# Decoder layer: top-k masked attention, context attention and gated low-rank experts

A Trainium2 kernel in raw Bass, and a series of changes to it. Each change is traced through the code, then its result is given.

schedule() builds one list of steps, and every engine walks that list once per trip n, running the steps for which it has a handler. A step's lag sets its batch to n + lag, so several batches are in flight, and a step whose batch lies outside 0 to 15 is skipped. TensorE writes small results into two PSUM banks that BANK hands out in turn; the dictionary taken records which count must be reached before a bank is used again. VectorE and ScalarE empty the banks and, with GpSimd, do the normalisation, top-k, rotation and three-part bf16 splits, while SP moves data by DMA. Semaphores with counts computed from the batch are what order the engines.

## The inputs

The reference program's inputs, by name, type and shape:

~~~text
x: float32 [16, 256, 256]
ctx_1024: float32 [16, 256, 256]
L0_attn_wq_w: float32 [256, 256]
L0_attn_wq_b: float32 [256]
L0_attn_wk_w: float32 [256, 256]
L0_attn_wk_b: float32 [256]
L0_attn_wv_w: float32 [256, 256]
L0_attn_wv_b: float32 [256]
L0_attn_wo_w: float32 [256, 256]
L0_attn_wo_b: float32 [256]
L0_attn_wqi_w: float32 [256, 64]
L0_attn_wqi_b: float32 [64]
L0_attn_wki_w: float32 [256, 64]
L0_attn_wki_b: float32 [64]
L0_ffn_Wg: float32 [256, 8]
L0_ffn_A: float32 [8, 256, 16]
L0_ffn_B: float32 [8, 16, 256]
~~~

## The kernel

This version passes the check below. Parts that the changes do not touch are left out, as marked.

~~~python
from contextlib import ExitStack
import concourse.bass as bass
from concourse import mybir
F32 = mybir.dt.float32
BF16 = mybir.dt.bfloat16
U32 = mybir.dt.uint32
ALU = mybir.AluOpType
ACT = mybir.ActivationFunctionType
AX = mybir.AxisListType
BATCH, SEQ, DIM = 16, 256, 256
HEADS, DH = 16, 16
IDX, TOPK, ASSOC = 64, 64, 128
EXPERTS, RANK = 8, 16
P = 128
TT = SEQ // P
HALVES = DIM // P
UNITS = HEADS // 2
GROUPS = HEADS // 4
PARTS = 3
PROD = 6 * DH
MROW = PROD
CROW = PROD + PARTS
ROWS = {1: CROW, 2: CROW + 4 * PARTS}
WIDTH = {1: 512, 2: 384}
NEG = -1.0e30
EPS = 1e-5
SCALE = DH ** -0.5
Q_RUNS = ((0, 3, 0), (3, 2, 0), (5, 1, 0))
K_RUNS = ((0, 1, 0), (1, 1, 0), (2, 1, 0), (3, 1, 1), (4, 1, 1), (5, 1, 2))
RUNS = {"q1": Q_RUNS, "q2": Q_RUNS, "k1": K_RUNS, "k2": K_RUNS}
def schedule():
    A = [[[], [], []] for _ in range(UNITS)]
    B = [[[], [], []] for _ in range(UNITS)]
    A[0][0] += [("load_x", 1), ("misc_carry", None)]
    A[0][2] += [("values", 2, 3, -4)]
    A[1][0] += [("m_turn", 1, 1, -1), ("stack_read", "k2", -2)]
    A[1][1] += [("o_turn", 2, 0, -4)]
    A[1][2] += [("ln_stats", 1, 1), ("ctx_values", -2)]
    A[2][0] += [("m_load", 1, 1, -1)]
    A[2][1] += [("o_turn", 2, 1, -4)]
    A[2][2] += [("values", 1, 0, -1), ("ln_apply", 1, 1), ("x_residual", -4)]
    A[3][0] += [("q2_turn", -2), ("load_ctx", -1)]
    A[3][2] += [("m_split", 2, 0, -3), ("ln_stats", 3, -4), ("split_rest", "q2", -2), ("split_low", "q2", -2)]
    A[4][1] += [("xn_turn", 1, 1)]
    A[4][2] += [("values", 1, 1, -1), ("ln_apply", 3, -4), ("x_bias", 0)]
    A[5][0] += [("m_turn", 2, 0, -3), ("stack_write", "q2", -2)]
    A[5][1] += [("project", "q1", 1)]
    A[6][0] += [("m_load", 2, 0, -3), ("stack_read", "q2", -2)]
    A[6][1] += [("xn_turn", 3, -4)]
    A[6][2] += [("values", 1, 2, -1), ("split_low", "q1", 1)]
    A[7][0] += [("project", "k1", 1), ("split_rest", "k1", 1), ("hold", -3)]
    A[7][1] += [("experts_in", -4)]
    A[7][2] += [("m_split", 2, 1, -3), ("gate", -4)]
    B[0][0] += [("stack_write", "q1", 1)]
    B[0][1] += [("mask_turn", 0)]
    B[0][2] += [("values", 1, 3, -1), ("gate_weights", -4), ("split_low", "k1", 1)]
    B[1][0] += [("m_turn", 2, 1, -3)]
    B[1][1] += [("idx_project", 1)]
    B[1][2] += [("rotate_k", -1)]
    B[2][0] += [("m_load", 2, 1, -3), ("stack_read", "q1", 1), ("o_turn", 1, 0, -1)]
    B[2][1] += [("o_turn", 1, 1, -1)]
    B[2][2] += [("values", 2, 0, -3)]
    B[3][0] += [("stack_write", "k1", 1), ("idx_scores", 1)]
    B[3][1] += [("h_turn", -4)]
    B[3][2] += [("m_split", 1, 0, 0)]
    B[4][0] += [("o_features", -1)]
    B[4][1] += [("k2_turn", -1)]
    B[4][2] += [("values", 2, 1, -3), ("split_rest", "k2", -1), ("split_low", "k2", -1)]
    B[5][0] += [("out_proj", -1)]
    B[5][1] += [("m_turn", 1, 0, 0), ("stack_read", "k1", 1)]
    B[5][2] += [("ln_stats", 2, -1)]
    B[6][0] += [("m_load", 1, 0, 0), ("experts_out", -4), ("stack_write", "k2", -1)]
    B[6][1] += [("project_v", 1)]
    B[6][2] += [("values", 2, 2, -3)]
    B[7][2] += [("m_split", 1, 1, 0), ("ln_apply", 2, -1), ("rotate_q", -1)]
    for r, (slots, u, lag) in enumerate([(B, 3, 1), (B, 4, 1), (B, 7, 1)] + [(A, u, 0) for u in (0, 1, 3, 4, 5)]):
        slots[u][2].insert(0, ("topk", r, lag))
    A[5][2].insert(0, ("split_rest", "q1", 1))
    steps = []
    for u in range(UNITS):
        steps += A[u][0] + [("scores", 1, u, -1)] + A[u][1] + [("maxima", 2, u, -3)]
        steps += A[u][2]
    for u in range(UNITS):
        steps += B[u][0] + [("scores", 2, u, -3)] + B[u][1] + [("maxima", 1, u, 0)] + B[u][2]
    return steps
SCHEDULE = schedule()
USES_MISC = ("m_turn", "xn_turn", "project", "project_v", "idx_project", "idx_scores", "mask_turn", "o_turn",
             "o_features", "out_proj", "k2_turn", "q2_turn", "experts_in", "h_turn", "experts_out")
BANK = {s[:-1]: i % 2 for i, s in enumerate(s for s in SCHEDULE if s[0] in USES_MISC)}
LAGS = [s[-1] for s in SCHEDULE if s[-1] is not None]
FIRST = -max(LAGS)
LAST = BATCH - 1 - min(LAGS)
LOOP = 1 - min(LAGS)
TRIPS = (BATCH - max(LAGS) - LOOP) // 2
def decoder_layer(nc, x, ctx_in_dram, wq, wk, wv, wo, wi, bqk, bv, bo, bi, wgh, wb, rope_q, rope_k,
                  count_q, count_k, out):
    with ExitStack() as stack:
        def sb(name, shape, dt=F32):
            return stack.enter_context(nc.sbuf_tensor(name, shape, dt))
        def ps(name, shape, dt=F32):
            return stack.enter_context(nc.psum_tensor(name, shape, dt))
        def sem(name):
            return stack.enter_context(nc.semaphore(name))
        wq_sb, wk_sb, wv_sb, wo_sb = (sb(n, [P, HALVES, DIM]) for n in ("wq_sb", "wk_sb", "wv_sb", "wo_sb"))
        wi_sb = sb("wi_sb", [P, HALVES, 2 * IDX])
        wgh_sb = sb("wgh_sb", [P, HALVES, EXPERTS * RANK + EXPERTS])
        wb_sb = sb("wb_sb", [P, DIM])
        bqk_sb = sb("bqk_sb", [P, 4])
        bi_sb = sb("bi_sb", [IDX, 2])
        bv_sb, bo_sb = sb("bv_sb", [P, DIM]), sb("bo_sb", [P, DIM])
        rq_sb, rk_sb = sb("rq_sb", [P, 2, TT, DIM]), sb("rk_sb", [P, 2, TT, DIM])
        ident, ident_b = sb("ident", [P, P]), sb("ident_b", [P, P], BF16)
        causal_kq, causal_qk = sb("causal_kq", [P, 2, P], BF16), sb("causal_qk", [P, 2, P], BF16)
        eps_t, mhalf, one_t = (sb(n, [P, TT]) for n in ("eps_t", "mhalf", "one_t"))
        held_back = sb("held_back", [P, 1])
        eid = sb("eid", [P, EXPERTS])
        stk = {t: [sb(f"{t}_stack{i}", [P, HEADS, SEQ], BF16) for i in range(2)] for t in RUNS}
        parts = {t: sb(f"{t}_parts", [P, HALVES, PARTS, SEQ], BF16) for t in RUNS}
        rest = {t: sb(f"{t}_rest", [P, HALVES, SEQ]) for t in RUNS}
        vals = {a: [sb(f"vals{a}_{i}", [P, TT, HEADS, 32]) for i in range(2)] for a in (1, 2)}
        x_in = [sb(f"x_in{i}", [P, TT, DIM]) for i in range(2)]
        xb = [sb(f"xb{i}", [P, TT, DIM]) for i in range(2)]
        x1 = [sb(f"x1_{i}", [P, TT, DIM]) for i in range(2)]
        x1_held = [sb(f"x1_held{i}", [P, TT, DIM]) for i in range(2)]
        x2, y = sb("x2", [P, TT, DIM]), sb("y", [P, TT, DIM])
        xn = {i: sb(f"xn{i}", [P, TT, DIM]) for i in (1, 2, 3)}
        xnT = {i: sb(f"xnT{i}", [P, HALVES, SEQ]) for i in (1, 3)}
        ctx_t = sb("ctx_t", [P, TT, DIM])
        rot_a, rot_b = {}, {}
        for t in ("q2", "k2"):
            rot_a[t], rot_b[t] = sb(f"rot_a_{t}", [P, TT, DIM]), sb(f"rot_b_{t}", [P, TT, DIM])
        rotated = {t: sb(f"rotated_{t}", [P, TT, DIM]) for t in ("q2", "k2")}
        stats = {i: sb(f"stats{i}", [P, TT, 6]) for i in (1, 2, 3)}
        mv = {i: sb(f"mv{i}", [P, TT, 2]) for i in (1, 2, 3)}
# ... lines 135 to 160 left out
        scr = {t: nc.dram_tensor(f"scr_{t}", [HALVES, PARTS, P, SEQ], BF16).ap() for t in RUNS}
        m_scr = {a: [nc.dram_tensor(f"m_scr{a}_{g}", [PARTS * 8, SEQ], BF16).ap() for g in range(2)] for a in (1, 2)}
        loaded_early, loaded_late = sem("loaded_early"), sem("loaded_late")
        zeroed, consts = sem("zeroed"), sem("consts")
        x_loaded, ctx_loaded = sem("x_loaded"), sem("ctx_loaded")
        sp_ready = sem("sp_ready")
# ... lines 167 to 201 left out
        x2_done = sem("x2_done")
        ra_done = {t: sem(f"ra_done_{t}") for t in ("q2", "k2")}
        rb_done = {t: sem(f"rb_done_{t}") for t in ("q2", "k2")}
        rot_done = {t: sem(f"rot_done_{t}") for t in ("q2", "k2")}
        gh_raw, gh_done = sem("gh_raw"), sem("gh_done")
        g_max = sem("g_max")
# ... lines 208 to 210 left out
        G_STEPS = 9
        def count(per, b, k):
            return min(b * per + k, BATCH * per) if isinstance(b, int) else b * per + k
        def some(per, b, k):
            return not isinstance(b, int) or b * per + k > 0
        def first(b):
            return isinstance(b, int) and b == 0
        def iterate(eng, handlers):
            def iteration(n, parity):
                for name, *args, lag in SCHEDULE:
                    if name not in handlers:
                        continue
                    if lag is None:
                        handlers[name](n)
                        continue
                    b = n + lag
                    if not (isinstance(b, int) and not 0 <= b < BATCH):
                        handlers[name](b, (parity + lag) % 2, *args)
            for n in range(FIRST, LOOP):
                iteration(n, n % 2)
# ... lines 231 to 235 left out
        def misc_of(*step):
            return misc_banks[BANK[step]]
        def st_of(a, h):
            return st[(h + 1) % 3 if a == 1 else h % 3]
        tok = "(t p) d -> p t d"
        by_half = "(f p) n -> p f n"
        EARLY = [(wq_sb[:], wq.rearrange(by_half, p=P)), (bqk_sb[:], bqk), (wk_sb[:], wk.rearrange(by_half, p=P)),
                 (wi_sb[:], wi.rearrange(by_half, p=P)), (bi_sb[:], bi), (wv_sb[:], wv.rearrange(by_half, p=P)),
                 (bv_sb[:], bv.partition_broadcast(P))]
        LATE = [(stk["k1"][i][MROW:CROW], count_k[0:PARTS]) for i in range(2)]
# ... lines 246 to 249 left out
        for i in range(2):
            LATE += [(stk["q2"][i][CROW:ROWS[2]], count_q), (stk["k2"][i][MROW:ROWS[2]], count_k)]
        block = stack.enter_context(nc.Block())
        @block.sync
        def _(sp):
# ... lines 255 to 267 left out
            def load_ctx(b, par):
                if some(1, b - 1, 1):
                    sp.wait_ge(rot_done["k2"], count(1, b - 1, 1))
                if some(1, b - 1, 1):
                    sp.wait_ge(v_done[2], count(1, b - 1, 1))
                sp.sem_inc(sp_ready, 1)
                sp.dma_start(ctx_t[:], ctx_in_dram[b].rearrange(tok, p=P)).then_inc(ctx_loaded, 16)
            def stack_write(b, par, t):
                if some(16 * len(RUNS[t]), b, 0):
                    sp.wait_ge(stk_done[t], count(16 * len(RUNS[t]), b, 0))
                sp.wait_ge(low_done[t], count(2, b, 2))
                for f in range(HALVES):
                    sp.dma_start(scr[t][f].rearrange("r p s -> p r s"), parts[t][:, f]).then_inc(scr_done[t], 16)
            def stack_read(b, par, t):
                a = int(t[1])
                if some(UNITS, b - 1, 0):
                    sp.wait_ge(st_ready[a], count(HEADS, b - 1, 0))
                sp.wait_ge(scr_done[t], count(16 * HALVES, b, 16 * HALVES))
                rows = scr[t].rearrange("f r (d g) s -> f (r d) (g s)", d=DH)
                for blk, n, part in RUNS[t]:
                    dst = stk[t][par][blk * DH:(blk + n) * DH].rearrange("p (f g) s -> p f (g s)", f=HALVES)
                    sp.dma_start(dst, rows[:, part * DH:(part + n) * DH].rearrange("f r s -> r f s"))\
                      .then_inc(stk_done[t], 16)
            def m_turn(b, par, a, g):
                sp.wait_ge(m_out[a], count(2, b, g + 1))
                sp.dma_start(m_scr[a][g], m_rows[a][g][:]).then_inc(m_written[a][g], 16)
            def m_load(b, par, a, g):
                sp.wait_ge(m_written[a][g], count(16, b, 16))
                sp.dma_start(stk[f"q{a}"][par][MROW:MROW + PARTS, 8 * g:8 * g + 8, :],
                             m_scr[a][g].rearrange("(r h) s -> r h s", r=PARTS)).then_inc(m_done[a][g], 16)
            def hold(b, par):
                if some(2, b - 1, 0):
                    sp.wait_ge(x2_done, count(1, b - 1, 0))
                sp.wait_ge(x1_done, count(1, b, 1))
                sp.dma_start(x1_held[par][:], x1[par][:]).then_inc(held, 16)
            def experts_out(b, par):
                sp.wait_ge(y_done, count(1, b, 1))
                sp.sem_inc(sp_ready, 1)
                sp.dma_start(out[b].rearrange(tok, p=P), y[:]).then_inc(stored, 16)
            iterate(sp, dict(load_x=load_x, load_ctx=load_ctx, stack_write=stack_write, stack_read=stack_read,
                             m_turn=m_turn, m_load=m_load, hold=hold, experts_out=experts_out))
            sp.wait_ge(stored, 16 * BATCH)
            for t in RUNS:
                sp.wait_ge(scr_done[t], 16 * HALVES * BATCH)
            for a in (1, 2):
                for g in range(2):
                    sp.wait_ge(m_written[a][g], 16 * BATCH)
        @block.gpsimd
        def _(pool):
            for t in (ident, ident_b, causal_kq, causal_qk):
                pool.memset(t[:], 0.0).then_inc(zeroed, 1)
            pool.memset(eps_t[:], EPS)
            pool.memset(mhalf[:], -0.5)
            pool.memset(one_t[:], 1.0)
            for e in range(EXPERTS):
                pool.memset(eid[:, e:e + 1], float(e))
            pool.wait_ge(zeroed, 4)
            for t in (ident, ident_b):
                pool.affine_select(out=t[:], in_=t[:], compare_op=ALU.not_equal, fill=1.0, base=0,
                                   pattern=[[-1, P]], channel_multiplier=1)
            pool.affine_select(out=causal_kq[:], in_=causal_kq[:], compare_op=ALU.is_ge, fill=NEG, base=0,
                               pattern=[[0, 2], [1, P]], channel_multiplier=-1)
            pool.affine_select(out=causal_qk[:], in_=causal_qk[:], compare_op=ALU.is_ge, fill=NEG, base=0,
                               pattern=[[0, 2], [-1, P]], channel_multiplier=1).then_inc(consts, 1)
            for v in (*vals[1], *vals[2]):
                ins = pool.memset(v[:], 1.0)
            ins.then_inc(consts, 1)
            pool.wait_ge(consts, 2)
            def ln_stats(b, par, i):
                if some(1, b, 0):
                    pool.wait_ge(ln_done[i], count(1, b, 0))
                pool.wait_ge(ln_mv[i], count(1, b, 1))
                pool.tensor_tensor(var_eps[i][:], mv[i][:, :, 1], eps_t[:], ALU.add).then_inc(ln_rstd[i], 1)
                pool.wait_ge(ln_rstd[i], count(2, b, 1))
                pool.tensor_tensor(rstd[i][:], var_eps[i][:], mhalf[:], ALU.pow).then_inc(ln_rstd[i], 1)
            def x_bias(b, par):
                if some(1, b - 2, 1):
                    pool.wait_ge(x1_done, count(1, b - 2, 1))
                if first(b):
                    pool.wait_ge(loaded_late, 16 * len(LATE))
                pool.wait_ge(x_loaded, count(16, b, 16))
                pool.tensor_tensor(xb[par][:], x_in[par][:], bo_sb[:].unsqueeze(1).broadcast_to([P, TT, DIM]),
                                   ALU.add).then_inc(xb_done, 1)
            def split_low(b, par, t):
                if some(16 * HALVES, b, 0):
                    pool.wait_ge(scr_done[t], count(16 * HALVES, b, 0))
                pool.wait_ge(rest_done[t], count(1, b, 1))
                pool.tensor_tensor(parts[t][:, :, 1, :], rest[t][:],
                                   one_t[:].unsqueeze(2).broadcast_to([P, HALVES, SEQ]), ALU.mult).then_inc(low_done[t], 1)
                pool.wait_ge(low_done[t], count(2, b, 1))
                pool.tensor_tensor(parts[t][:, :, 2, :], rest[t][:], parts[t][:, :, 1, :], ALU.subtract)\
                    .then_inc(low_done[t], 1)
            def m_split(b, par, a, g):
                src, dst = neg_max[a][:, :, 8 * g:8 * g + 8], m_parts[a][g]
                one = one_t[:].unsqueeze(2).broadcast_to([P, TT, 8])
                if some(2, b - 1, g + 1):
                    pool.wait_ge(m_raw[a], count(2, b - 1, g + 1))
                pool.wait_ge(mx_done[a], count(HEADS, b, 8 * g + 8))
                pool.tensor_tensor(dst[:, :, 0:8], src, one, ALU.mult).then_inc(m_step[a], 1)
                pool.wait_ge(m_step[a], count(8, b, 4 * g + 1))
                pool.tensor_tensor(m_rest[a][:], src, dst[:, :, 0:8], ALU.subtract).then_inc(m_step[a], 1)
                pool.wait_ge(m_step[a], count(8, b, 4 * g + 2))
                pool.tensor_tensor(dst[:, :, 8:16], m_rest[a][:], one, ALU.mult).then_inc(m_step[a], 1)
                pool.wait_ge(m_step[a], count(8, b, 4 * g + 3))
                pool.tensor_tensor(dst[:, :, 16:24], m_rest[a][:], dst[:, :, 8:16], ALU.subtract)\
                    .then_inc(m_step[a], 1)
            def x_residual(b, par):
                pool.wait_ge(held, count(16, b, 16))
                if some(1, b - 1, 1):
                    pool.wait_ge(y_done, count(1, b - 1, 1))
                pool.wait_ge(o_done[2], count(2, b, 2))
                pool.tensor_tensor(x2[:], x1_held[par][:], o[2][:], ALU.add).then_inc(x2_done, 1)
            def swapped(t, src, table):
                s = src[:].rearrange("p t (i e) -> p t i e", e=2)
                d = rot_b[t][:].rearrange("p t (i e) -> p t i e", e=2)
                w = table[:, 1].rearrange("p t (i e) -> p t i e", e=2)
                pool.tensor_tensor(d[:, :, :, 0], s[:, :, :, 1], w[:, :, :, 0], ALU.mult)
                pool.tensor_tensor(d[:, :, :, 1], s[:, :, :, 0], w[:, :, :, 1], ALU.mult).then_inc(rb_done[t], 1)
            def rotation_sum(t):
                lie = "p t (f g d) -> p (t f) g d"
                pool.tensor_tensor(rotated[t][:].rearrange("p t (f d g) -> p (t f) g d", f=HALVES, d=DH),
                                   rot_a[t][:].rearrange(lie, f=HALVES, d=DH),
                                   rot_b[t][:].rearrange(lie, f=HALVES, d=DH), ALU.add).then_inc(rot_done[t], 1)
            def rotate_k(b, par):
                pool.wait_ge(ctx_loaded, count(16, b, 16))
                pool.tensor_tensor(rot_a["k2"][:], ctx_t[:], rk_sb[:, 0], ALU.mult).then_inc(ra_done["k2"], 1)
                swapped("k2", ctx_t, rk_sb)
                if some(1, b, 0):
                    pool.wait_ge(raw_ready["k2"], count(1, b, 0))
                pool.wait_ge(ra_done["k2"], count(1, b, 1))
                pool.wait_ge(rb_done["k2"], count(1, b, 1))
                rotation_sum("k2")
            def rotate_q(b, par):
                pool.wait_ge(ln_done[2], count(1, b, 1))
                pool.tensor_tensor(rot_a["q2"][:], xn[2][:], rq_sb[:, 0], ALU.mult).then_inc(ra_done["q2"], 1)
                swapped("q2", xn[2], rq_sb)
                if some(1, b, 0):
                    pool.wait_ge(raw_ready["q2"], count(1, b, 0))
                pool.wait_ge(ra_done["q2"], count(1, b, 1))
                pool.wait_ge(rb_done["q2"], count(1, b, 1))
                rotation_sum("q2")
            iterate(pool, dict(ln_stats=ln_stats, x_bias=x_bias, m_split=m_split, x_residual=x_residual, split_low=split_low, rotate_k=rotate_k,
                               rotate_q=rotate_q))
        @block.scalar
        def _(act):
            act.wait_ge(consts, 2)
            def scores(b, par, a, u):
                if u >= 4:
# ... lines 416 to 421 left out
                for h in range(2 * u, 2 * u + 2):
                    act.wait_ge(st_ready[a], count(HEADS, b, h + 1))
                    act.activation(expo[u % 4][:, h % 2, 0:WIDTH[a]], st_of(a, h)[:, 0:WIDTH[a]], ACT.Exp, scale=SCALE)\
                       .then_inc(exp_done[a], 1)
            def values(b, par, a, g):
                act.wait_ge(pv_ready[a], count(GROUPS, b, g + 1))
                act.activation(oT[a][:, g, :], pv[:, g % 2, :], ACT.Copy).then_inc(pv_done[a], 1)
            def m_turn(b, par, a, g):
                misc = misc_of("m_turn", a, g)
                if some(16, b, 0):
                    act.wait_ge(m_written[a][g], count(16, b, 0))
                act.wait_ge(m_raw[a], count(2, b, g + 1))
                act.activation(m_rows[a][g][:], misc[0:PARTS * 8, 0:P].bitcast(BF16), ACT.Copy).then_inc(m_out[a], 1)
            def xn_turn(b, par, i):
                misc = misc_of("xn_turn", i)
                act.wait_ge(turned[i], count(1, b, 1))
                act.activation(xnT[i][:].rearrange("p f s -> p (f s)"), misc[:], ACT.Copy).then_inc(turned_out[i], 1)
            def high(b, t):
                misc = misc_of("project", t) if t[1] == "1" else misc_of(t + "_turn")
                if some(16 * HALVES, b, 0):
                    act.wait_ge(scr_done[t], count(16 * HALVES, b, 0))
                if first(b) and t == "q1":
                    act.wait_ge(loaded_early, 16 * len(EARLY))
                act.wait_ge(raw_ready[t], count(1, b, 1))
                for f in range(HALVES):
                    src = misc[:, f * SEQ:(f + 1) * SEQ]
                    if t[1] == "1":
                        c = f + (2 if t == "k1" else 0)
                        i = act.activation(parts[t][:, f, 0, :], src, ACT.Identity, bias=bqk_sb[:, c:c + 1])
                    else:
                        i = act.activation(parts[t][:, f, 0, :], src, ACT.Copy)
                i.then_inc(high_done[t], 1)
            def idx_project(b, par):
                misc = misc_of("idx_project")
                act.wait_ge(ip_raw, count(1, b, 1))
                act.activation(idxT[:, 0:SEQ], misc[0:IDX, 0:SEQ], ACT.Identity, bias=bi_sb[:, 0:1])
                act.activation(idxT[:, SEQ:SEQ + ASSOC], misc[0:IDX, SEQ:SEQ + ASSOC], ACT.Identity,
                               bias=bi_sb[:, 1:2]).then_inc(ip_done, 1)
            def idx_scores(b, par):
                misc = misc_of("idx_scores")
                if some(1, b, 0):
                    act.wait_ge(mask_done, count(1, b, 0))
                act.wait_ge(is_raw, count(1, b, 1))
                act.activation(work[:].rearrange("p t k -> p (t k)"), misc[:, 0:TT * ASSOC], ACT.Relu)\
                   .then_inc(is_done, 1)
            def mask_turn(b, par):
                misc = misc_of("mask_turn")
                act.wait_ge(maskT_raw, count(1, b, 1))
                act.activation(maskT[:], misc[:, 0:P].bitcast(BF16), ACT.Copy).then_inc(maskT_done, 1)
            def o_features(b, par):
                misc = misc_of("o_features")
                act.wait_ge(of_raw, count(1, b, 1))
                act.activation(o1T[:].rearrange("p f s -> p (f s)"), misc[:], ACT.Copy).then_inc(of_done, 1)
            def ctx_values(b, par):
                if some(GROUPS, b - 1, 0):
                    act.wait_ge(pv_ready[2], count(GROUPS, b - 1, 0))
                act.wait_ge(ctx_loaded, count(16, b, 16))
                for t in range(TT):
                    i = act.activation(vals[2][par][:, t, :, 0:DH], ctx_t[:, t, :].rearrange("p (h d) -> p h d", d=DH),
                                       ACT.Copy)
                i.then_inc(v_done[2], 1)
            def gate(b, par):
                act.wait_ge(g_step, count(G_STEPS, b, 2))
                act.activation(gexp[:], gap[:], ACT.Exp).then_inc(g_exp, 1)
            def experts_in(b, par):
                misc = misc_of("experts_in")
                if some(G_STEPS, b, 0):
                    act.wait_ge(g_step, count(G_STEPS, b, 0))
                act.wait_ge(gh_raw, count(1, b, 1))
                src = misc[:, 0:TT * 136].rearrange("p (t c) -> p t c", t=TT)
                act.activation(hid[:], src[:, :, 0:P], ACT.Copy)
                act.activation(logits[:], src[:, :, P:P + EXPERTS], ACT.Copy).then_inc(gh_done, 1)
            def h_turn(b, par):
                misc = misc_of("h_turn")
                act.wait_ge(ht_raw, count(1, b, 1))
                act.activation(hT[:], misc[:, 0:SEQ], ACT.Copy).then_inc(ht_done, 1)
            iterate(act, dict(scores=scores, values=values, m_turn=m_turn, xn_turn=xn_turn,
                              project=lambda b, par, t: high(b, t), k2_turn=lambda b, par: high(b, "k2"),
                              q2_turn=lambda b, par: high(b, "q2"), idx_project=idx_project, idx_scores=idx_scores,
                              mask_turn=mask_turn, o_features=o_features, ctx_values=ctx_values, gate=gate,
                              experts_in=experts_in, h_turn=h_turn))
        @block.vector
        def _(dve):
            LN_IN = {1: lambda par: x_in[par], 2: lambda par: x1[par], 3: lambda par: x2}
# ... lines 506 to 516 left out
            def topk(b, par, r):
# ... lines 518 to 527 left out
                if r == 7:
# ... lines 529 to 534 left out
                    dve.tensor_scalar(mask[:], work[:], 0.0, NEG, ALU.is_ge, ALU.mult).then_inc(mask_done, 1)
            def ln_stats(b, par, i):
                src = LN_IN[i](par)
                if i == 1:
                    dve.wait_ge(x_loaded, count(16, b, 16))
                if i == 2:
                    dve.wait_ge(x1_done, count(1, b, 1))
                if i == 3:
                    dve.wait_ge(x2_done, count(1, b, 1))
                if some(2, b, 0):
                    dve.wait_ge(ln_rstd[i], count(2, b, 0))
                for t in range(TT):
                    ins = dve.bn_stats(stats[i][:, t, :], src[:, t, :])
                ins.then_inc(ln_bn, 1)
                dve.wait_ge(ln_bn, 1)
                dve.sem_clear(ln_bn)
                for t in range(TT):
                    ins = dve.bn_aggr(mv[i][:, t, :], stats[i][:, t, :])
                ins.then_inc(ln_mv[i], 1)
            def ln_apply(b, par, i):
                src = LN_IN[i](par)
                if i in turned:
                    if some(1, b, 0):
                        dve.wait_ge(turned[i], count(1, b, 0))
                else:
                    if some(1, b, 0):
                        dve.wait_ge(rot_done["q2"], count(1, b, 0))
                dve.wait_ge(ln_mv[i], count(1, b, 1))
                dve.wait_ge(ln_rstd[i], count(2, b, 2))
# ... lines 564 to 566 left out
                ins.then_inc(ln_done[i], 1)
            def split_rest(b, par, t):
                misc = misc_of("project", t) if t[1] == "1" else misc_of(t + "_turn")
                if some(2, b, 0):
                    dve.wait_ge(low_done[t], count(2, b, 0))
                if first(b) and t == "q1":
                    dve.wait_ge(loaded_early, 16 * len(EARLY))
                    dve.wait_ge(consts, 2)
                dve.wait_ge(raw_ready[t], count(1, b, 1))
                dve.wait_ge(high_done[t], count(1, b, 1))
                if t[1] == "1":
                    for f in range(HALVES):
                        c = f + (2 if t == "k1" else 0)
                        i = dve.scalar_tensor_tensor(out=rest[t][:, f, :], in0=misc[:, f * SEQ:(f + 1) * SEQ],
                                                     scalar=bqk_sb[:, c:c + 1], in1=parts[t][:, f, 0, :],
# ... lines 582 to 586 left out
            def project_v(b, par):
                misc = misc_of("project_v")
                if some(GROUPS, b - 1, 0):
                    dve.wait_ge(pv_ready[1], count(GROUPS, b - 1, 0))
                dve.wait_ge(v_raw, count(1, b, 1))
                for t in range(TT):
                    i = dve.tensor_tensor(vals[1][par][:, t, :, 0:DH],
                                          misc[:, t * DIM:(t + 1) * DIM].rearrange("p (h d) -> p h d", d=DH),
                                          bv_sb[:].rearrange("p (h d) -> p h d", d=DH), ALU.add)
                i.then_inc(v_done[1], 1)
# ... lines 597 to 607 left out
            def out_proj(b, par):
                misc = misc_of("out_proj")
                if some(16, b - 1, 0):
                    dve.wait_ge(held, count(16, b - 1, 0))
                dve.wait_ge(xb_done, count(1, b, 1))
                dve.wait_ge(wo_raw, count(1, b, 1))
                dve.tensor_tensor(x1[par][:], misc[:].rearrange("p (t d) -> p t d", t=TT), xb[par][:], ALU.add)\
                   .then_inc(x1_done, 1)
            def gate(b, par):
                dve.wait_ge(gh_done, count(1, b, 1))
                dve.memset(held_back[:], 0.0)
# ... lines 619 to 628 left out
                dve.tensor_copy(top_f[:], top_i[:, :, 0:2]).then_inc(g_step, 1)
            def gate_weights(b, par):
                dve.wait_ge(g_exp, count(1, b, 1))
                dve.tensor_scalar(gden[:], gexp[:], 1.0, None, ALU.add).then_inc(g_step, 1)
# ... lines 633 to 652 left out
            def experts_out(b, par):
                misc = misc_of("experts_out")
                if some(16, b, 0):
                    dve.wait_ge(stored, count(16, b, 0))
                dve.wait_ge(fo_raw, count(1, b, 1))
                dve.tensor_tensor(y[:], misc[:].rearrange("p (t d) -> p t d", t=TT), x2[:], ALU.add)\
                   .then_inc(y_done, 1)
            iterate(dve, dict(maxima=maxima, topk=topk, ln_stats=ln_stats, ln_apply=ln_apply,
                              split_rest=split_rest,
                              project_v=project_v, o_turn=o_turn, out_proj=out_proj, gate=gate,
                              gate_weights=gate_weights, experts_out=experts_out))
        @block.tensor
        def _(pe):
            pe.wait_ge(consts, 1)
            taken = {}
            def misc_carry(n):
                if not isinstance(n, int) or n == LOOP + 2 * TRIPS:
                    taken[misc_of("project_v").name] = (v_done[1], count(1, n, 1))
                    taken[misc_of("experts_out").name] = (y_done, count(1, n - 5, 1))
            def two_diagonals(tile):
                return tile[:].rearrange("p (t c) -> p t c", t=2)[:, :, 0:P]
# ... lines 674 to 699 left out
            def maxima(b, par, a, u):
# ... lines 701 to 710 left out
                for h in range(2 * u, 2 * u + 2):
# ... lines 712 to 727 left out
                    i.then_inc(mx_ready[a], 1)
            def values(b, par, a, g):
                if g == 0:
                    pe.wait_ge(v_done[a], count(1, b, 1))
# ... lines 732 to 745 left out
                i.then_inc(pv_ready[a], 1)
            def m_turn(b, par, a, g):
                misc = misc_of("m_turn", a, g)
                if misc.name in taken:
                    pe.wait_ge(*taken[misc.name])
                pe.wait_ge(m_step[a], count(8, b, 4 * g + 4))
                for t in range(TT):
                    i = pe.transpose(misc[:, 0:P].bitcast(BF16)[0:PARTS * 8, t * P:(t + 1) * P], m_parts[a][g][:, t, :], ident_b[:])
                i.then_inc(m_raw[a], 1)
                taken[misc.name] = (m_out[a], count(2, b, g + 1))
            def turn(misc, src):
                for f in range(HALVES):
                    for t in range(TT):
                        i = pe.transpose(misc[:, f * SEQ + t * P:f * SEQ + (t + 1) * P],
                                         src[:, t, f * P:(f + 1) * P], ident[:])
                return i
            def xn_turn(b, par, i):
                misc = misc_of("xn_turn", i)
                if misc.name in taken:
                    pe.wait_ge(*taken[misc.name])
                pe.wait_ge(ln_done[i], count(1, b, 1))
                turn(misc, xn[i]).then_inc(turned[i], 1)
                taken[misc.name] = (turned_out[i], count(1, b, 1))
            def project(b, par, t):
                misc = misc_of("project", t)
                w = wq_sb if t == "q1" else wk_sb
                if misc.name in taken:
                    pe.wait_ge(*taken[misc.name])
                if first(b) and t == "q1":
                    pe.wait_ge(loaded_early, 16 * len(EARLY))
                pe.wait_ge(turned_out[1], count(1, b, 1))
# ... lines 777 to 782 left out
            def project_v(b, par):
                misc = misc_of("project_v")
                if misc.name in taken:
                    pe.wait_ge(*taken[misc.name])
                for t in range(TT):
                    for c in range(HALVES):
                        i = pe.matmul(misc[:, t * DIM:(t + 1) * DIM], xnT[1][:, c, t * P:(t + 1) * P], wv_sb[:, c, :],
                                      start=(c == 0), stop=(c == 1))
                i.then_inc(v_raw, 1)
                taken[misc.name] = (v_done[1], count(1, b, 1))
            def idx_project(b, par):
                misc = misc_of("idx_project")
                if misc.name in taken:
                    pe.wait_ge(*taken[misc.name])
                for k, n in ((0, SEQ), (1, ASSOC)):
                    for c in range(HALVES):
                        i = pe.matmul(misc[0:IDX, k * SEQ:k * SEQ + n], wi_sb[:, c, k * IDX:(k + 1) * IDX],
                                      xnT[1][:, c, 0:n], start=(c == 0), stop=(c == 1))
                i.then_inc(ip_raw, 1)
                taken[misc.name] = (ip_done, count(1, b, 1))
            def idx_scores(b, par):
                misc = misc_of("idx_scores")
                if misc.name in taken:
                    pe.wait_ge(*taken[misc.name])
                pe.wait_ge(ip_done, count(1, b, 1))
                for t in range(TT):
                    i = pe.matmul(misc[:, t * ASSOC:(t + 1) * ASSOC], idxT[:, t * P:(t + 1) * P],
                                  idxT[:, SEQ:SEQ + ASSOC], start=True, stop=True)
                i.then_inc(is_raw, 1)
                taken[misc.name] = (is_done, count(1, b, 1))
            def mask_turn(b, par):
                misc = misc_of("mask_turn")
                if misc.name in taken:
                    pe.wait_ge(*taken[misc.name])
                pe.wait_ge(mask_done, count(1, b, 1))
                for t in range(TT):
                    i = pe.transpose(misc[:, 0:P].bitcast(BF16)[:, t * P:(t + 1) * P], mask[:, t, :], ident_b[:])
                i.then_inc(maskT_raw, 1)
                taken[misc.name] = (maskT_done, count(1, b, 1))
            def o_turn(b, par, a, t):
                misc = misc_of("o_turn", a, t)
                if misc.name in taken:
                    pe.wait_ge(*taken[misc.name])
                pe.wait_ge(pv_done[a], count(GROUPS, b, GROUPS))
                for g in range(GROUPS):
                    i = pe.transpose(misc[:, g * P:(g + 1) * P], oT[a][:, g, t * P:(t + 1) * P], ident[:])
                i.then_inc(o_raw[a], 1)
                taken[misc.name] = (o_done[a], count(2, b, t + 1))
            def o_features(b, par):
                misc = misc_of("o_features")
                if misc.name in taken:
                    pe.wait_ge(*taken[misc.name])
                pe.wait_ge(o_done[1], count(2, b, 2))
                turn(misc, o[1]).then_inc(of_raw, 1)
                taken[misc.name] = (of_done, count(1, b, 1))
# ... lines 838 to 848 left out
            def rotated_turn(b, t):
                misc = misc_of(t + "_turn")
                if misc.name in taken:
                    pe.wait_ge(*taken[misc.name])
                pe.wait_ge(rot_done[t], count(1, b, 1))
                turn(misc, rotated[t]).then_inc(raw_ready[t], 1)
                taken[misc.name] = (rest_done[t], count(1, b, 1))
            def experts_in(b, par):
                misc = misc_of("experts_in")
                if misc.name in taken:
                    pe.wait_ge(*taken[misc.name])
                pe.wait_ge(turned_out[3], count(1, b, 1))
                for t in range(TT):
                    for c in range(HALVES):
                        i = pe.matmul(misc[:, t * 136:(t + 1) * 136], xnT[3][:, c, t * P:(t + 1) * P],
                                      wgh_sb[:, c, :], start=(c == 0), stop=(c == 1))
                i.then_inc(gh_raw, 1)
                taken[misc.name] = (gh_done, count(1, b, 1))
            def h_turn(b, par):
                misc = misc_of("h_turn")
                if misc.name in taken:
                    pe.wait_ge(*taken[misc.name])
                pe.wait_ge(g_step, count(G_STEPS, b, G_STEPS))
                for t in range(TT):
                    i = pe.transpose(misc[:, t * P:(t + 1) * P], hidw[:, t, :], ident[:])
                i.then_inc(ht_raw, 1)
                taken[misc.name] = (ht_done, count(1, b, 1))
            def experts_out(b, par):
                misc = misc_of("experts_out")
                if misc.name in taken:
                    pe.wait_ge(*taken[misc.name])
                pe.wait_ge(ht_done, count(1, b, 1))
                for t in range(TT):
                    i = pe.matmul(misc[:, t * DIM:(t + 1) * DIM], hT[:, t * P:(t + 1) * P], wb_sb[:],
                                  start=True, stop=True)
                i.then_inc(fo_raw, 1)
                taken[misc.name] = (y_done, count(1, b, 1))
            handlers = dict(misc_carry=misc_carry, scores=scores, maxima=maxima, values=values, m_turn=m_turn, xn_turn=xn_turn,
                            project=project, project_v=project_v, idx_project=idx_project, idx_scores=idx_scores,
                            mask_turn=mask_turn, o_turn=o_turn, o_features=o_features, out_proj=out_proj,
                            k2_turn=lambda b, par: rotated_turn(b, "k2"), q2_turn=lambda b, par: rotated_turn(b, "q2"),
                            experts_in=experts_in, h_turn=h_turn, experts_out=experts_out)
            iterate(pe, handlers)
_CONSTS = ("rope_q", "rope_k", "count_q", "count_k")
_INS = ["x", "ctx", "wq", "wk", "wv", "wo", "wi", "bqk", "bv", "bo", "bi", "wgh", "wb", *_CONSTS]
def constants():
# ... lines 895 to 903 left out
    for s in (scale, f(1.0) / scale):
        cos, sin = np.cos(angle) * s, np.sin(angle) * s
        c = np.tile(np.repeat(cos, 2, axis=1), (1, HEADS))
        signed = np.tile(np.stack([-sin, sin], axis=-1).reshape(SEQ, DH), (1, HEADS))
# ... lines 908 to 924 left out
def kernel(**inputs):
# ... lines 926 to 940 left out
    args = [nc.dram_tensor(f"in_{n}", arrays[n].shape, mybir.dt.from_np(arrays[n].dtype), kind="ExternalInput").ap()
            for n in _INS]
    args.append(nc.dram_tensor("out_0", (BATCH, SEQ, DIM), F32, kind="ExternalOutput").ap())
# ... lines 944 to 947 left out
~~~

## The check

Each version is built for the chip and then run in the instruction-level simulator with its race detector on. The run must end, and the outputs must be finite and agree with the reference within bounds. A version can fail by a data race (a PSUM bank conflict among them), a semaphore race, a deadlock, NaN or inf, wrong values, a read of memory that it has not written, or a refusal by the build. The simulator fills memory that was never written with NaN and refuses most reads of bytes that still belong to an earlier tile.

## Change 1, to the kernel above

~~~diff
--- before.py
+++ after.py
@@ -38,13 +38,12 @@
     A[1][2] += [("ln_stats", 1, 1), ("ctx_values", -2)]
     A[2][0] += [("m_load", 1, 1, -1)]
     A[2][1] += [("o_turn", 2, 1, -4)]
-    A[2][2] += [("values", 1, 0, -1), ("ln_apply", 1, 1), ("x_residual", -4)]
+    A[2][2] += [("values", 1, 0, -1)]
     A[3][0] += [("q2_turn", -2), ("load_ctx", -1)]
-    A[3][2] += [("m_split", 2, 0, -3), ("ln_stats", 3, -4), ("split_rest", "q2", -2), ("split_low", "q2", -2)]
+    A[3][2] += [("m_split", 2, 0, -3), ("x_residual", -4), ("ln_stats", 3, -4), ("split_rest", "q2", -2), ("split_low", "q2", -2)]
     A[4][1] += [("xn_turn", 1, 1)]
     A[4][2] += [("values", 1, 1, -1), ("ln_apply", 3, -4), ("x_bias", 0)]
-    A[5][0] += [("m_turn", 2, 0, -3), ("stack_write", "q2", -2)]
-    A[5][1] += [("project", "q1", 1)]
+    A[5][1] += [("m_turn", 2, 0, -3), ("stack_write", "q2", -2), ("project", "q1", 1)]
     A[6][0] += [("m_load", 2, 0, -3), ("stack_read", "q2", -2)]
     A[6][1] += [("xn_turn", 3, -4)]
     A[6][2] += [("values", 1, 2, -1), ("split_low", "q1", 1)]
@@ -76,6 +75,7 @@
     for r, (slots, u, lag) in enumerate([(B, 3, 1), (B, 4, 1), (B, 7, 1)] + [(A, u, 0) for u in (0, 1, 3, 4, 5)]):
         slots[u][2].insert(0, ("topk", r, lag))
     A[5][2].insert(0, ("split_rest", "q1", 1))
+    A[2][2].insert(0, ("ln_apply", 1, 1))
     steps = []
     for u in range(UNITS):
         steps += A[u][0] + [("scores", 1, u, -1)] + A[u][1] + [("maxima", 2, u, -3)]
~~~

The change puts ("ln_apply", 1, 1) at the front of A[2][2], moves ("x_residual", -4) to A[3][2] behind m_split, and moves m_turn and stack_write for q2 from A[5][0] to A[5][1]. Two things are to be checked: whether x_residual raises x2_done without its waits closing a cycle through m_split and ln_stats, and whether m_turn and project "q1" still take their misc banks only after the previous reader finishes.

At n = 18 x_residual handles batch 14 and waits for `held` >= 240, `y_done` >= 14 and `o_done[2]` >= 30. The hold, experts_out and o_turn that raise these counts are reached earlier, the first two in trip 17, and neither m_split nor ln_stats raises these counts, so no cycle closes. The misc steps keep their order: m_turn (2, 0) follows q2_turn in its bank, project "q1" follows xn_turn 1, and both open with `pe.wait_ge(*taken[misc.name])`.

What decides is `held`. In the same trip hold, batch 15, raises it from 240 to 256. SP's steps at lags 1 to -2 are out of range. hold waits `x2_done` >= 14, raised by x_residual of batch 13, and `x1_done` >= 16. m_turn waits `m_out[2]` >= 31, which leads back through `m_step[2]` >= 124 to m_split, and Pool now issues m_split before x_residual. In trip 17 stack_write still awaits `low_done["q2"]`, raised behind x_residual; trip 18 has no stack_write.

So hold is not ordered after Pool's wait for 240. The Trainium skill's DMA page states that two DMAs sharing a semaphore can fill each other's counts.

Verdict: it fails with a semaphore race.

Result: the version failed with a semaphore race.

~~~text
SemaphoreRace: SP (I-752) increments semaphore 193:held from 240 to 256 and is not ordered after Pool (I-1674)'s wait for it >= 240, which can be met by SP (I-738) (incremented it to 240) and also by this update: on hardware the wait may pass after either.
~~~

## Change 2, to the kernel above

~~~diff
--- before.py
+++ after.py
@@ -47,10 +47,11 @@
     A[5][1] += [("project", "q1", 1)]
     A[6][0] += [("m_load", 2, 0, -3), ("stack_read", "q2", -2)]
     A[6][1] += [("xn_turn", 3, -4)]
+    A[5][2] += [("split_rest", "q1", 1)]
     A[6][2] += [("values", 1, 2, -1), ("split_low", "q1", 1)]
-    A[7][0] += [("project", "k1", 1), ("split_rest", "k1", 1), ("hold", -3)]
+    A[7][0] += [("project", "k1", 1), ("hold", -3)]
     A[7][1] += [("experts_in", -4)]
-    A[7][2] += [("m_split", 2, 1, -3), ("gate", -4)]
+    A[7][2] += [("m_split", 2, 1, -3), ("split_rest", "k1", 1), ("gate", -4)]
     B[0][0] += [("stack_write", "q1", 1)]
     B[0][1] += [("mask_turn", 0)]
     B[0][2] += [("values", 1, 3, -1), ("gate_weights", -4), ("split_low", "k1", 1)]
@@ -73,9 +74,8 @@
     B[6][1] += [("project_v", 1)]
     B[6][2] += [("values", 2, 2, -3)]
     B[7][2] += [("m_split", 1, 1, 0), ("ln_apply", 2, -1), ("rotate_q", -1)]
-    for r, (slots, u, lag) in enumerate([(B, 3, 1), (B, 4, 1), (B, 7, 1)] + [(A, u, 0) for u in (0, 1, 3, 4, 5)]):
+    for r, (slots, u, lag) in enumerate([(B, 3, 1), (B, 7, 1)] + [(A, u, 0) for u in range(6)]):
         slots[u][2].insert(0, ("topk", r, lag))
-    A[5][2].insert(0, ("split_rest", "q1", 1))
     steps = []
     for u in range(UNITS):
         steps += A[u][0] + [("scores", 1, u, -1)] + A[u][1] + [("maxima", 2, u, -3)]
@@ -332,7 +332,6 @@
             for v in (*vals[1], *vals[2]):
                 ins = pool.memset(v[:], 1.0)
             ins.then_inc(consts, 1)
-            pool.wait_ge(consts, 2)
             def ln_stats(b, par, i):
                 if some(1, b, 0):
                     pool.wait_ge(ln_done[i], count(1, b, 0))
~~~

The change reassigns topk rounds 1 to 4 to other slots, places split_rest "q1" behind topk and split_rest "k1" in A[7][2], and deletes the Pool engine's pool.wait_ge(consts, 2). Two things are to be checked: whether the memsets of eps_t and mhalf are ordered before the reads in Pool's first ln_stats, and whether mask_turn overwrites the misc bank of project "k1" only after split_rest has read it.

`pool.memset(eps_t[:], EPS)` carries no increment, and Pool first reads `eps_t` in ln_stats for i = 1, batch 0, at n = -1. Before that read Pool passes two waits. `pool.wait_ge(zeroed, 4)` is met by the four memsets ahead of `eps_t`; `ln_mv[1]` >= 1 is raised by DVE behind `x_loaded` and `ln_bn`. The `ln_done` wait is skipped at b = 0, and Pool no longer awaits `consts`. Nothing awaited follows the memset, so write and read are unordered. `mhalf` is read one instruction later, behind `ln_rstd[1]`, so `eps_t` is met first.

The Trainium skill's GPSIMD page says that consecutive Pool instructions are no barrier between cores, and names stale reads of partitions another core wrote. Here each core reads rows that it filled itself, so that harm does not arise on a chip; the check still demands a completion wait.

At the second place split_rest and topk are not in USES_MISC, so BANK is unchanged. mask_turn opens with `pe.wait_ge(*taken[misc.name])`, and A[7][2] precedes B[0][1]. Only `eps_t` breaks.

Verdict: it fails with a data race.

Result: the version failed with a data race.

~~~text
RaceCondition: Single-core race (core 0)
READ(eps_t) without proper synchronization with prior op WRITE(eps_t) which is Pool instruction #9, but this READ is only synchronized with Pool instructions through #8.
Prior Instruction I-778 :  PL Memset out=[dt.float32@eps_t_set:[[2, 128], [1, 2]]] mode=Const constant=925353388 
Current Instruction I-807 :  PL TensorTensor wait:S[ln_mv1]>=1 out=[dt.float32@var_eps1_set:[[2, 128], [1, 2]]] in=[dt.float32@mv1_set+1:[[4, 128], [2, 2]], dt.float32@eps_t_set:[[2, 128], [1, 2]]] op=AluOpType.add  update:S[ln_rstd1]++1
~~~

## Change 3, to the kernel above

~~~diff
--- before.py
+++ after.py
@@ -47,10 +47,11 @@
     A[5][1] += [("project", "q1", 1)]
     A[6][0] += [("m_load", 2, 0, -3), ("stack_read", "q2", -2)]
     A[6][1] += [("xn_turn", 3, -4)]
+    A[5][2] += [("split_rest", "q1", 1)]
     A[6][2] += [("values", 1, 2, -1), ("split_low", "q1", 1)]
-    A[7][0] += [("project", "k1", 1), ("split_rest", "k1", 1), ("hold", -3)]
+    A[7][0] += [("project", "k1", 1), ("hold", -3)]
     A[7][1] += [("experts_in", -4)]
-    A[7][2] += [("m_split", 2, 1, -3), ("gate", -4)]
+    A[7][2] += [("m_split", 2, 1, -3), ("split_rest", "k1", 1), ("gate", -4)]
     B[0][0] += [("stack_write", "q1", 1)]
     B[0][1] += [("mask_turn", 0)]
     B[0][2] += [("values", 1, 3, -1), ("gate_weights", -4), ("split_low", "k1", 1)]
@@ -73,9 +74,8 @@
     B[6][1] += [("project_v", 1)]
     B[6][2] += [("values", 2, 2, -3)]
     B[7][2] += [("m_split", 1, 1, 0), ("ln_apply", 2, -1), ("rotate_q", -1)]
-    for r, (slots, u, lag) in enumerate([(B, 3, 1), (B, 4, 1), (B, 7, 1)] + [(A, u, 0) for u in (0, 1, 3, 4, 5)]):
+    for r, (slots, u, lag) in enumerate([(B, 3, 1), (B, 7, 1)] + [(A, u, 0) for u in range(6)]):
         slots[u][2].insert(0, ("topk", r, lag))
-    A[5][2].insert(0, ("split_rest", "q1", 1))
     steps = []
     for u in range(UNITS):
         steps += A[u][0] + [("scores", 1, u, -1)] + A[u][1] + [("maxima", 2, u, -3)]
~~~

The change runs topk rounds 2 to 7 in A[0] through A[5] and round 1 in B[7], places split_rest "q1" behind topk in A[5][2], and moves split_rest "k1" to A[7][2]. Two things are to be checked: whether the topk rounds still run in order on work and raise mask_done before mask_turn, and whether mask_turn takes the bank of project "k1" only after rest_done["k1"].

Round 0 sits in B[3] and round 1 in B[7] at lag 1; rounds 2 to 7 sit in A[0] to A[5] at lag 0. For batch b these are trips b - 1 and b, so DVE issues rounds 0 to 7 in rising order, once each. Act refills `work` for batch b + 1 in B[3][0] of trip b, after `mask_done` >= b + 1. Round 7 raises that count in A[5][2] of the same trip, with the instruction that reads `work` last. mask_turn, in B[0][1] of trip b, waits for the same count, so the first place holds.

BANK numbers only USES_MISC steps, and neither topk nor split_rest is one. project "k1", experts_in and mask_turn stay 8, 9 and 10, in banks 0, 1 and 0. mask_turn opens with `pe.wait_ge(*taken[misc.name])` on the entry for bank 0; project, which records it in lines left out, is not edited, and in the passing kernel that entry already has to cover split_rest's read, as the `rest_done[t]` entry of rotated_turn does. split_rest "k1" in A[7][2] is reached before B[0][1]: it waits for the previous batch's `low_done["k1"]` and for `raw_ready["k1"]` and `high_done["k1"]`, whose steps all precede mask_turn. split_low follows in B[0][2], so no circle forms.

Verdict: it passes the check.

Result: the version passed the check.
